# Two-layer block: FFN-gated recurrence, then single-head attention gated by channel mixing

A Trainium2 kernel in raw Bass for eight cores, and a series of changes to it. Each change is traced through the code, then its result is given.

Each core handles one batch element of 2048 tokens in two halves of 1024. The first layer normalises tokens, runs gate, up and down projections, and scans a gated recurrence on VectorE; the second builds a token-shift channel mix and softmax attention, and adds their product to the residual. TensorE accumulates in eight PSUM banks, handed out by `bank()` except for banks 0 to 5 in the attention loop, ScalarE and VectorE empty them, and weights stream through an eight-slot ring at `WR` in the one large SBUF tensor `S`. Order between engines comes from semaphores: `Line.did` adds 1 for each counted instruction, `dma` adds 16, and `Line.after` waits for the counts in the tokens it is given. On `DVE` and `ACT`, `own` also makes every `after` wait for that engine's own latest count.

## The inputs

The reference program's inputs, by name, type and shape, before any split over the cores:

~~~text
L0_attn_x: float32 [8, 2048, 1024]
L0_attn_Wz: float32 [1024, 1024]
L0_attn_bz: float32 [1024]
L0_attn_Wh: float32 [1024, 1024]
L0_attn_bh: float32 [1024]
L0_ffn_w_gate: int32 [3072, 1024]
L0_ffn_w_up: int32 [3072, 1024]
L0_ffn_w_down: int32 [1024, 3072]
L1_attn_W_qkv: float32 [3072, 1024]
L1_ffn_W_r: float32 [1024, 1024]
L1_ffn_W_k: float32 [1024, 1024]
L1_ffn_W_v: float32 [1024, 1024]
L1_ffn_mu_r: float32 [1024]
L1_ffn_mu_k: float32 [1024]
~~~

## The kernel

This version passes the check below.

~~~python
import collections
import contextlib
import numpy as np
import ml_dtypes
import concourse.bass as bass
import concourse.mybir as mybir
from concourse.bass_utils import run_bass_kernel_spmd
F32 = mybir.dt.float32
BF16 = mybir.dt.bfloat16
I32 = mybir.dt.int32
AF = mybir.ActivationFunctionType
ALU = mybir.AluOpType
AX = mybir.AxisListType
D, T, H = 1024, 2048, 3072
HT = 1024
SP = 512
NC8, NM, NT = 8, 24, 16
QSCALE = float(D) ** -0.5
FSCALE = 1.0 / (127.0 * 127.0)
EPS_LN = 1e-5
EPS_A = 1e-8
XN = 0
HB = XN + 16384
X1 = HB + 24576
XRK = X1 + 16384
TMP = XRK + 16384
WR = TMP + 8192
ZZ = WR + 8192
ST = ZZ + 10240
MD = ST + 2048
COLS = MD + 1024
KACT, WQ, WK = HB, HB + 8192, HB + 16384
PT0, PB = HB, HB + 16384
XRH, XKH = (XRK, X1), (XRK + 8192, X1 + 8192)
WD = ZZ
HS = ZZ + 6144
GG = HS + 2048
AQK = ZZ
class Sem:
    def __init__(self, h, name):
        self.h, self.name, self.n = h, name, 0
class Line:
    def __init__(self, eng, sem=None, own=False):
        self.eng, self.sem, self.own, self.seen = eng, sem, own, {}
    def after(self, *toks):
        if self.own:
            toks += ((self.sem, self.sem.n),)
        for t in toks:
            if t is not None and t[1] > self.seen.get(t[0].name, 0):
                self.eng.wait_ge(t[0].h, t[1])
                self.seen[t[0].name] = t[1]
    def did(self, ins):
        ins.then_inc(self.sem.h, 1)
        self.sem.n += 1
        return (self.sem, self.sem.n)
def build_program():
    nc = bass.Bass("TRN2", target_bir_lowering=False)
    te, ve, se = nc.tensor, nc.vector, nc.scalar
    def din(name, shape, dt):
        return nc.dram_tensor(name, shape, dt, kind="ExternalInput").ap()
    xt = din("xt", [D, T], F32)
    xk = din("xtok", [T, D], F32)
    wz = din("wz", [NC8, 128, D], F32)
    wh = din("wh", [NC8, 128, D], F32)
    cb = din("cb", [128, 32], F32)
    wg = din("wg", [NM, 128, D], I32)
    wu = din("wu", [NM, 128, D], I32)
    wd = din("wd", [NC8, 128, H], I32)
    wqn = din("wqn", [NC8, 128, D], F32)
    wkn = din("wkn", [NC8, 128, D], F32)
    wvt = din("wvt", [NC8, 128, D], F32)
    wr = din("wr", [NC8, 128, D], F32)
    wk = din("wk", [NC8, 128, D], F32)
    wv = din("wv", [NC8, 128, D], F32)
    onesd = din("onesd", [128, 128], BF16)
    identd = din("identd", [128, 128], BF16)
    out = nc.dram_tensor("out", [D, T], F32, kind="ExternalOutput").ap()
    x1s = nc.dram_tensor("x1s", [NC8, 128, T], F32, kind="Internal").ap()
    gs = nc.dram_tensor("gs", [NC8, 128, T], BF16, kind="Internal").ap()
    es = contextlib.ExitStack()
    S = es.enter_context(nc.sbuf_tensor("S", [128, COLS], BF16))
    ones = es.enter_context(nc.sbuf_tensor("ones", [128, 128], BF16))
    ident = es.enter_context(nc.sbuf_tensor("ident", [128, 128], BF16))
    CB = es.enter_context(nc.sbuf_tensor("CB", [128, 64], F32))
    BN = es.enter_context(nc.sbuf_tensor("BN", [128, 16 * 12], F32))
    MV = es.enter_context(nc.sbuf_tensor("MV", [128, 64], F32))
    DG = es.enter_context(nc.sbuf_tensor("DG", [128, 256], BF16))
    PS = es.enter_context(nc.psum_tensor("PS", [128, 4096], F32))
    def bf(col, n):
        return S[:, col:col + n]
    def fp(col, n):
        return S[:, col:col + 2 * n].bitcast(F32)
    def sem(name):
        return Sem(es.enter_context(nc.semaphore(name)), name)
    def sems(name, n):
        return [sem(f"{name}{i}") for i in range(n)]
    PE, DVE, ACT = Line(te, sem("s_pe")), Line(ve, sem("s_dve"), True), Line(se, sem("s_act"), True)
    POOL, SYN = Line(nc.gpsimd), Line(nc.sync)
    def dma(line, dst, src, s):
        line.eng.dma_start(dst, src).then_inc(s.h, 16)
        s.n += 16
        return (s, s.n)
    bank_free = [None] * 8
    ring = collections.deque(range(8))
    def bank():
        b = ring[0]
        ring.rotate(-1)
        PE.after(bank_free[b])
        return b
    def ps(b, n=512):
        return PS[:, b * 512:b * 512 + n]
    def psb(b):
        return PS[:, b * 512:(b + 1) * 512].bitcast(BF16)
    def mms(dst, pairs):
        n = len(pairs)
        for i, (l, r) in enumerate(pairs):
            ins = te.matmul(dst, l, r, start=(i == 0), stop=(i == n - 1))
        return PE.did(ins)
    def mul(o, a, b):
        return DVE.did(ve.tensor_mul(o, a, b))
    def chunks(ap, c):
        return ap.rearrange("p (c j) -> p c j", c=c)
    wseq = []
    w_sem = sems("s_w", 8)
    w_free = [None] * 8
    w_tok = []
    def w_load():
        k = len(w_tok)
        if k < len(wseq):
            POOL.after(w_free[k % 8])
            w_tok.append(dma(POOL, bf(WR + (k % 8) * 1024, 1024), wseq[k], w_sem[k % 8]))
    def w_done(k, tok):
        w_free[k % 8] = tok
        w_load()
    def w_tile(k, c):
        return S[:, WR + (k % 8) * 1024 + c * 128:WR + (k % 8) * 1024 + (c + 1) * 128]
    for h in range(2):
        for m in range(NM):
            wseq += [wg[m], wu[m]]
        for e in range(NC8):
            wseq += [wz[e], wh[e]]
    for h in range(2):
        wseq += [wk[o] for o in range(NC8)]
        for o in range(NC8):
            wseq += [wv[o], wr[o]]
    wpos = 0
    d_sem = sems("s_d", 2)
    d_free = [None, None]
    d_tok = []
    def d_load():
        k = len(d_tok)
        if k < 16:
            POOL.after(d_free[k % 2])
            d_tok.append(dma(POOL, bf(WD + (k % 2) * 3072, 3072), wd[k % 8], d_sem[k % 2]))
    with es:
        c_sem = sem("s_c")
        for dst, src in ((CB[:, 0:32], cb), (ones[:], onesd), (ident[:], identd)):
            c_tok = dma(SYN, dst, src, c_sem)
        NBZ, BH, MUR, MUK, EPS = 32, 8, 16, 24, 40
        xk_sem = sems("s_xk", 8)
        def x_tile(i):
            return fp(X1 + (i % 8) * 2048, 1024)
        xk_tok = [dma(SYN, x_tile(i), xk[i * 128:(i + 1) * 128, :], xk_sem[i]) for i in range(8)]
        for _ in range(8):
            w_load()
        d_load()
        d_load()
        eps_tok = DVE.did(ve.memset(CB[:, EPS:EPS + 1], EPS_LN))
        DVE.after(c_tok)
        nbz_tok = DVE.did(ve.tensor_scalar(CB[:, NBZ:NBZ + 8], CB[:, 0:8], -1.0, None, ALU.mult))
        ACT.after(eps_tok, nbz_tok)
        PE.after(c_tok)
        ln0_tok = {}
        xn_tok = {}
        xnb_free = [None] * 4
        xfree = {}
        def ln0_stats(i):
            DVE.after(xk_tok[i])
            x = x_tile(i)
            b = BN[:, i * 12:i * 12 + 12]
            DVE.did(ve.bn_stats(b[:, 0:6], x[:, 0:512]))
            t = DVE.did(ve.bn_stats(b[:, 6:12], x[:, 512:1024]))
            DVE.after(t)
            ln0_tok[i] = DVE.did(ve.bn_aggr(MV[:, i * 2:i * 2 + 2], b))
        def ln0_rstd(i, n=1):
            var = MV[:, i * 2:(i + n) * 2].rearrange("p (t k) -> p t k", k=2)[:, :, 1:2]
            rs = MV[:, 32 + i:32 + i + n].rearrange("p (t k) -> p t k", k=1)
            ACT.after(ln0_tok[i + n - 1])
            t = ACT.did(se.activation(rs, var, AF.Ln, bias=CB[:, EPS:EPS + 1]))
            ACT.after(t)
            t = ACT.did(se.activation(rs, rs, AF.Exp, scale=-0.5))
            for q in range(i, i + n):
                ln0_tok[q] = t
        def ln0_norm(i):
            xb = bf(XRK + (i % 4) * 1024, 1024)
            DVE.after(ln0_tok[i], xnb_free[i % 4])
            t = DVE.did(ve.tensor_scalar(xb, x_tile(i), MV[:, i * 2:i * 2 + 1], MV[:, 32 + i:33 + i],
                                         ALU.subtract, ALU.mult))
            ln0_tok[i] = t
            xfree[i] = t
            if i + 8 < NT:
                SYN.after(t)
                xk_tok.append(dma(SYN, x_tile(i + 8), xk[(i + 8) * 128:(i + 9) * 128, :], xk_sem[i]))
        def ln0_transpose(i):
            xb = bf(XRK + (i % 4) * 1024, 1024)
            PE.after(ln0_tok[i])
            b = bank()
            for c in range(NC8):
                ins = te.transpose(psb(b)[:, c * 128:(c + 1) * 128], xb[:, c * 128:(c + 1) * 128], ident[:])
            t = PE.did(ins)
            xnb_free[i % 4] = t
            h, off = i // 8, (i % 8) * 128
            dst = chunks(bf(XN + h * 8192, 8192), 8)[:, :, off:off + 128]
            ACT.after(t)
            t = ACT.did(se.activation(dst, chunks(psb(b), 8), AF.Identity))
            bank_free[b] = t
            xn_tok[i] = t
        for i in range(8):
            ln0_stats(i)
            ln0_rstd(i)
            ln0_norm(i)
            if i < 4:
                ln0_transpose(i)
        late0 = collections.deque()
        for i in range(8, NT, 4):
            late0.append(lambda i=i: [ln0_stats(q) for q in range(i, i + 4)])
            late0.append(lambda i=i: (ln0_rstd(i, 4), [ln0_norm(q) for q in range(i, i + 4)]))
            late0.append(lambda: None)
            late0.append(lambda i=i: [ln0_transpose(q) for q in range(i, i + 2)])
            late0.append(lambda i=i: [ln0_transpose(q) for q in range(i + 2, i + 4)])
        hs_free = collections.deque([None] * 4)
        hs_slot = collections.deque(range(4))
        h_tok = {}
        def xn_span(h, c, s):
            return S[:, XN + h * 8192 + c * 1024 + s * 512:XN + h * 8192 + c * 1024 + (s + 1) * 512]
        def gate_up(h, m, s, k):
            PE.after(w_tok[k])
            bg = bank()
            mm = mms(ps(bg), [(w_tile(k, c), xn_span(h, c, s)) for c in range(NC8)])
            q = hs_slot[0]
            hs_slot.rotate(-1)
            sil = bf(HS + q * 512, 512)
            ACT.after(mm, hs_free.popleft())
            at = ACT.did(se.activation(sil, ps(bg), AF.Silu, scale=1.0 / 127.0))
            bank_free[bg] = at
            PE.after(w_tok[k + 1])
            bu = bank()
            mm = mms(ps(bu), [(w_tile(k + 1, c), xn_span(h, c, s)) for c in range(NC8)])
            DVE.after(mm, at)
            vt = mul(bf(HB + m * 1024 + s * 512, 512), sil, ps(bu))
            bank_free[bu] = vt
            hs_free.append(vt)
            h_tok[m, s] = vt
            return mm
        x1_sem = sems("s_x1", 8)
        xs_sem = sems("s_xs", 8)
        x_tok, xs_tok, x1_tok = {}, {}, {}
        g_free = [None, None]
        mix_free = [None, None]
        scan_tok = {}
        CAR = 48
        def x_load(h, e):
            x_tok[h, e] = dma(SYN, fp(X1 + e * 2048, 1024), xt[e * 128:(e + 1) * 128, h * HT:(h + 1) * HT], x1_sem[e])
        def down_mix(h, e, kd, k):
            gslot = GG + (e % 2) * 1024
            PE.after(d_tok[kd])
            gt = None
            for s in range(2):
                b = bank()
                if e == 0:
                    PE.after(h_tok[NM - 1, s])
                mm = mms(ps(b), [(S[:, WD + (kd % 2) * 3072 + m * 128:WD + (kd % 2) * 3072 + (m + 1) * 128],
                                  bf(HB + m * 1024 + s * 512, 512)) for m in range(NM)])
                ACT.after(mm, g_free[e % 2])
                gt = ACT.did(se.activation(bf(gslot + s * 512, 512), ps(b), AF.Silu, scale=FSCALE))
                bank_free[b] = gt
            d_free[kd % 2] = mm
            d_load()
            av = fp(TMP + (e % 2) * 4096, 1024)
            zv = fp(TMP + (e % 2) * 4096 + 2048, 1024)
            PE.after(w_tok[k], w_tok[k + 1])
            for s in range(2):
                c0 = slice(s * 512, (s + 1) * 512)
                b = bank()
                mm = mms(ps(b), [(w_tile(k, c), xn_span(h, c, s)) for c in range(NC8)])
                ACT.after(mm, mix_free[e % 2])
                at = ACT.did(se.activation(av[:, c0], ps(b), AF.Sigmoid, scale=-1.0, bias=CB[:, NBZ + e:NBZ + e + 1]))
                bank_free[b] = at
                b = bank()
                mm = mms(ps(b), [(w_tile(k + 1, c), xn_span(h, c, s)) for c in range(NC8)])
                DVE.after(at)
                zt = DVE.did(ve.tensor_scalar(zv[:, c0], av[:, c0], 1.0, -1.0, ALU.subtract, ALU.mult))
                DVE.after(zt, mm)
                bt = DVE.did(ve.scalar_tensor_tensor(zv[:, c0], ps(b), CB[:, BH + e:BH + e + 1], zv[:, c0],
                                                     ALU.add, ALU.mult))
                bank_free[b] = bt
            w_done(k, mm)
            w_done(k + 1, mm)
            t = DVE.did(ve.tensor_scalar(av, av, EPS_A, None, ALU.add))
            DVE.after(t, bt, scan_tok.get(e))
            init = 0.0 if h == 0 else CB[:, CAR + e:CAR + e + 1]
            t = DVE.did(ve.tensor_tensor_scan(zv, av, zv, init, ALU.mult, ALU.add))
            DVE.after(t)
            if h == 0:
                scan_tok[e] = DVE.did(ve.tensor_copy(CB[:, CAR + e:CAR + e + 1], zv[:, 1023:1024]))
            DVE.after(gt)
            t = mul(zv, zv, bf(gslot, 1024))
            g_free[e % 2] = t
            DVE.after(t, x_tok[h, e])
            x1v = fp(X1 + e * 2048, 1024)
            t = DVE.did(ve.tensor_add(x1v, zv, x1v))
            mix_free[e % 2] = t
            x1_tok[h, e] = t
            SYN.after(t)
            xs_tok[h, e] = dma(SYN, x1s[e, :, h * HT:(h + 1) * HT], x1v, xs_sem[e])
            return mm
        mub, rstd = fp(ST, 512), fp(ST + 1024, 512)
        xn1_tok = {}
        xrk_tok = {}
        def ln1_steps(h, xn_ready):
            XR, XK = XRH[h], XKH[h]
            steps = []
            st = {}
            for s in range(2):
                xv = chunks(fp(X1, 8192), 8)[:, :, s * 512:(s + 1) * 512]
                xb = bf(TMP, 4096)
                sq = bf(TMP + 4096, 4096)
                def cast(xv=xv, xb=xb, sq=sq):
                    DVE.after(x1_tok[h, 7], st.get("tmp"))
                    st["xb"] = DVE.did(ve.tensor_copy(chunks(xb, 8), xv))
                    ACT.after(x1_tok[h, 7], st.get("tmp"))
                    st["sq"] = ACT.did(se.activation(chunks(sq, 8), xv, AF.Square))
                def sums(xb=xb, sq=sq):
                    PE.after(st["xb"])
                    st["bx"] = bank()
                    st["mx"] = mms(ps(st["bx"]), [(ones[:], xb[:, c * 512:(c + 1) * 512]) for c in range(NC8)])
                    PE.after(st["sq"])
                    st["bq"] = bank()
                    st["mq"] = mms(ps(st["bq"]), [(ones[:], sq[:, c * 512:(c + 1) * 512]) for c in range(NC8)])
                def stat():
                    DVE.after(st["mx"], st.get("aff"))
                    t = DVE.did(ve.tensor_scalar(mub, ps(st["bx"]), 1.0 / D, None, ALU.mult))
                    bank_free[st["bx"]] = t
                    DVE.after(t)
                    t = mul(rstd, mub, mub)
                    DVE.after(t, st["mq"])
                    t = DVE.did(ve.scalar_tensor_tensor(rstd, ps(st["bq"]), 1.0 / D, rstd, ALU.mult, ALU.subtract))
                    bank_free[st["bq"]] = t
                    ACT.after(t)
                    t = ACT.did(se.activation(rstd, rstd, AF.Ln, bias=CB[:, EPS:EPS + 1]))
                    ACT.after(t)
                    st["rstd"] = ACT.did(se.activation(rstd, rstd, AF.Exp, scale=-0.5))
                def affine(q, s=s):
                    xq = chunks(fp(X1 + q * 8192, 4096), 4)[:, :, s * 512:(s + 1) * 512]
                    tq = chunks(fp(TMP + q * 4096, 2048), 4)
                    mb = bass.broadcast_tensor_aps(xq, mub.rearrange("p (c j) -> p c j", c=1))[1]
                    rb = bass.broadcast_tensor_aps(xq, rstd.rearrange("p (c j) -> p c j", c=1))[1]
                    dst = chunks(bf(XN + h * 8192 + q * 4096, 4096), 4)[:, :, s * 512:(s + 1) * 512]
                    DVE.after(st["mq"])
                    t = DVE.did(ve.tensor_sub(tq, xq, mb))
                    DVE.after(t, st["rstd"], xn_ready)
                    t = mul(dst, tq, rb)
                    st["tmp"] = st["aff"] = t
                    xn1_tok[h, s] = t
                steps += [cast, lambda: None, sums, stat, lambda: affine(0), lambda: affine(1)]
                steps[-2] = lambda affine=affine: affine(0)
                steps[-1] = lambda affine=affine: affine(1)
            def edge():
                xf = chunks(bf(XN + h * 8192, 8192), 8)[:, :, 0:1]
                DVE.after(xn1_tok[h, 0], xn1_tok[h, 1])
                if h == 1:
                    DVE.after(*[xs_tok[1, e] for e in range(NC8)])
                dst = [chunks(bf(o, 8192), 8)[:, :, 0:1] for o in (XR, XK)]
                mus = [CB[:, o:o + 8].rearrange("p (c j) -> p c j", c=8) for o in (MUR, MUK)]
                if h == 0:
                    for o, mu in zip(dst, mus):
                        mul(o, xf, mu)
                else:
                    pv = chunks(bf(XN, 8192), 8)[:, :, 1023:1024]
                    df = chunks(bf(MD + 1016, 8), 8)
                    t = DVE.did(ve.tensor_sub(df, xf, pv))
                    DVE.after(t)
                    for o, mu in zip(dst, mus):
                        t = mul(o, df, mu)
                        DVE.after(t)
                        DVE.did(ve.tensor_add(o, o, pv))
            def mix(c, part):
                lo, hi = (1, 512) if part == 0 else (512, 1024)
                base = XN + h * 8192 + c * 1024
                x, p = S[:, base + lo:base + hi], S[:, base + lo - 1:base + hi - 1]
                df = S[:, MD:MD + hi - lo]
                DVE.after(xn1_tok[h, part], st.get("md"))
                t = DVE.did(ve.tensor_sub(df, x, p))
                DVE.after(t)
                DVE.did(ve.scalar_tensor_tensor(S[:, XR + c * 1024 + lo:XR + c * 1024 + hi], df,
                                                CB[:, MUR + c:MUR + c + 1], p, ALU.mult, ALU.add))
                t = DVE.did(ve.scalar_tensor_tensor(S[:, XK + c * 1024 + lo:XK + c * 1024 + hi], df,
                                                    CB[:, MUK + c:MUK + c + 1], p, ALU.mult, ALU.add))
                st["md"] = t
                xrk_tok[h, part] = t
            steps.append(edge)
            for part in range(2):
                for c in range(0, NC8, 2):
                    steps.append(lambda c=c, part=part: (mix(c, part), mix(c + 1, part)))
            return collections.deque(steps)
        def step(queue, n=1):
            for _ in range(n):
                if queue:
                    queue.popleft()()
        pe_tok = None
        late1 = None
        for h in range(2):
            order = [(m, s) for m in range(NM) for s in range(2)]
            if h == 0:
                order = [(m, 0) for m in range(3)] + [(m, 1) for m in range(3)] + order[6:]
            for n, (m, s) in enumerate(order):
                k = wpos + 2 * m
                if h == 0 and n == 1:
                    for i in range(4, 8):
                        ln0_transpose(i)
                if m == 0:
                    for i in range(8 * h + 4 * s, 8 * h + 4 * s + 4):
                        PE.after(xn_tok[i])
                mm = gate_up(h, m, s, k)
                if s == 1:
                    w_done(k, mm)
                    w_done(k + 1, mm)
                    if h == 0 and m >= 3:
                        step(late0)
                    elif h == 1:
                        step(late1)
                if h == 0 and not late0 and not x_tok:
                    SYN.after(*xfree.values())
                    for e in range(NC8):
                        x_load(0, e)
                if h == 1 and s == 1 and not late1 and (1, 0) not in x_tok:
                    for e in range(NC8):
                        SYN.after(xs_tok[0, e], xn1_tok[0, 1])
                        x_load(1, e)
            step(late1 if h else late0, 99)
            wpos += 2 * NM
            for e in range(NC8):
                pe_tok = down_mix(h, e, h * 8 + e, wpos + 2 * e)
            wpos += 2 * NC8
            late1 = ln1_steps(h, pe_tok)
            l0_tok = pe_tok
        f_sem = sem("s_fold")
        wvt_sem = sem("s_wvt")
        kt_slot = collections.deque(range(2))
        RS, TS, SG, GO = GG, HS, GG + 1024, ZZ
        r_free = [None] * 2
        t_free = [None] * 2
        go_sem = sems("s_go", 4)
        go_tok = [None] * 4
        g_tok = {}
        kact_tok = {}
        rk_free = [None, None]
        sg_free = None
        ng = 0
        wvt_tok = None
        POOL.after(l0_tok)
        for c in range(NC8):
            dma(POOL, bf(WQ + c * 1024, 1024), wqn[c], f_sem)
            fold_tok = dma(POOL, bf(WK + c * 1024, 1024), wkn[c], f_sem)
        for h in range(2):
            XR, XK = XRH[h], XKH[h]
            for o in range(NC8):
                k = wpos + o
                PE.after(w_tok[k])
                for s in range(2):
                    PE.after(xrk_tok[h, s])
                    b = bank()
                    mm = mms(ps(b), [(w_tile(k, c), S[:, XK + c * 1024 + s * 512:XK + c * 1024 + (s + 1) * 512])
                                     for c in range(NC8)])
                    rt = bf(HS + s * 512, 512)
                    ACT.after(mm, rk_free[s], *t_free)
                    at = ACT.did(se.activation(rt, ps(b), AF.Relu))
                    bank_free[b] = at
                    DVE.after(at)
                    rk_free[s] = kact_tok[s] = mul(bf(KACT + o * 1024 + s * 512, 512), rt, rt)
                w_done(k, mm)
                if h == 0:
                    step(late1)
            wpos += NC8
            for o in range(NC8):
                k = wpos + 2 * o
                PE.after(w_tok[k], w_tok[k + 1])
                bk, vm = [], []
                for s in range(2):
                    PE.after(kact_tok[s])
                    b = bank()
                    vm.append(mms(ps(b), [(w_tile(k, c), S[:, KACT + c * 1024 + s * 512:KACT + c * 1024 + (s + 1) * 512])
                                          for c in range(NC8)]))
                    bk.append(b)
                rtok = []
                for s in range(2):
                    b = bank()
                    mm = mms(ps(b), [(w_tile(k + 1, c), S[:, XR + c * 1024 + s * 512:XR + c * 1024 + (s + 1) * 512])
                                     for c in range(NC8)])
                    ACT.after(mm, r_free[s], *rk_free)
                    rtok.append(ACT.did(se.activation(bf(RS + s * 512, 512), ps(b), AF.Sigmoid)))
                    bank_free[b] = rtok[s]
                w_done(k, mm)
                w_done(k + 1, mm)
                tt = []
                for s in range(2):
                    tv = fp(HS + s * 1024, 512)
                    DVE.after(rtok[s], vm[s], t_free[s])
                    t = mul(tv, bf(RS + s * 512, 512), ps(bk[s]))
                    r_free[s] = bank_free[bk[s]] = t
                    tt.append(t)
                for s in range(2):
                    tv = fp(HS + s * 1024, 512)
                    sg = bf(SG + s * 512, 512)
                    ACT.after(tt[s], t_free[s])
                    at = ACT.did(se.activation(sg, tv, AF.Sigmoid))
                    gq = ng % 4
                    gv = bf(GO + gq * 512, 512)
                    DVE.after(at, go_tok[gq])
                    t_free[s] = mul(gv, tv, sg)
                    SYN.after(t_free[s])
                    go_tok[gq] = dma(SYN, gs[o, :, h * HT + s * SP:h * HT + (s + 1) * SP], gv, go_sem[gq])
                    g_tok[o, h, s] = go_tok[gq]
                    ng += 1
                if h == 0:
                    step(late1, 2)
                    if not late1 and wvt_tok is None:
                        POOL.after(xn1_tok[1, 1])
                        for c in range(NC8):
                            wvt_tok = dma(POOL, bf(TMP + c * 1024, 1024), wvt[c], wvt_sem)
            wpos += 2 * NC8
            rk_pe = mm
        PE.after(fold_tok)
        aq_tok = None
        for c in range(NC8):
            for hf in range(2):
                b = bank()
                mm = mms(ps(b), [(S[:, WQ + e * 1024 + c * 128:WQ + e * 1024 + (c + 1) * 128],
                                  S[:, WK + e * 1024 + hf * 512:WK + e * 1024 + (hf + 1) * 512]) for e in range(NC8)])
                ACT.after(mm, *t_free, *go_tok)
                aq_tok = ACT.did(se.activation(bf(AQK + c * 1024 + hf * 512, 512), ps(b), AF.Identity))
                bank_free[b] = aq_tok
        fold_pe = mm
        VV, YY = X1, XRK
        v_tok = {}
        y_tok = {}
        def xn_tile(tt, c):
            col = XN + (tt // 8) * 8192 + c * 1024 + (tt % 8) * 128
            return S[:, col:col + 128]
        def v_unit(tt, hf):
            PE.after(wvt_tok)
            b = bank()
            mm = mms(ps(b), [(xn_tile(tt, c), S[:, TMP + c * 1024 + hf * 512:TMP + c * 1024 + (hf + 1) * 512])
                             for c in range(NC8)])
            DVE.after(mm, *[xs_tok[1, e] for e in range(NC8)])
            v_tok[tt, hf] = DVE.did(ve.tensor_copy(bf(VV + tt * 1024 + hf * 512, 512), ps(b)))
            bank_free[b] = v_tok[tt, hf]
        def y_unit(e, q):
            PE.after(aq_tok)
            b = bank()
            mm = mms(ps(b), [(S[:, AQK + c * 1024 + e * 128:AQK + c * 1024 + (e + 1) * 128], xn_span(q // 2, c, q % 2))
                             for c in range(NC8)])
            DVE.after(mm)
            y_tok[e, q] = DVE.did(ve.tensor_copy(bf(YY + e * 2048 + q * 512, 512), ps(b)))
            bank_free[b] = y_tok[e, q]
        vq = collections.deque((tt, hf) for tt in range(NT) for hf in range(2))
        for _ in range(8):
            v_unit(*vq.popleft())
        for e in range(NC8):
            y_unit(e, 0)
        ring = collections.deque([6, 7])
        s_free = list(bank_free[0:4])
        p_free = [bank_free[4], bank_free[5]]
        pb_free = [None] * 4
        pt_tok = {}
        pt_free = [None, None]
        XC, GC, RB = WR, WR + 4096, WR + 6144
        OUTC = [ZZ + 8192, ZZ + 9216, ST, ST + 1024]
        xc_sem, gc_sem, o_sem = sems("s_xc", 4), sems("s_gc", 4), sems("s_o", 4)
        xc_tok, gc_tok, o_tok = {}, {}, {}
        fin_free = [None] * 4
        rb_tok = {}
        rbuf_free = [None, None]
        dg_free = [None]
        def fin_load(n):
            q, dc = n // 8, n % 8
            SYN.after(fin_free[n % 4], rk_pe, xs_tok[0, dc], xs_tok[1, dc], g_tok[dc, q // 2, q % 2])
            xc_tok[n] = dma(SYN, fp(XC + (n % 4) * 1024, 512), x1s[dc, :, q * 512:(q + 1) * 512], xc_sem[n % 4])
            gc_tok[n] = dma(SYN, bf(GC + (n % 4) * 512, 512), gs[dc, :, q * 512:(q + 1) * 512], gc_sem[n % 4])
        for n in range(4):
            fin_load(n)
        def mx(j, i):
            return CB[:, 56 + (j % 2) * 4 + i:57 + (j % 2) * 4 + i]
        exp_tok = {}
        def scores(j):
            for e in range(NC8):
                PE.after(y_tok[e, j // 4])
            PE.after(*s_free)
            t = []
            for sp in range(4):
                mm = mms(ps(sp), [(S[:, YY + c * 2048 + j * 128:YY + c * 2048 + (j + 1) * 128],
                                   xn_span(sp // 2, c, sp % 2)) for c in range(NC8)])
                if sp % 2:
                    DVE.after(mm, exp_tok.get(j - 2))
                    t.append(DVE.did(ve.reduce_max(mx(j, sp // 2), PS[:, (sp - 1) * 512:(sp + 1) * 512], axis=AX.X)))
            DVE.after(*t)
            t = DVE.did(ve.tensor_scalar(mx(j, 2), mx(j, 0), mx(j, 1), -QSCALE, ALU.max, ALU.mult))
            ACT.after(t, pb_free[j % 4], fold_pe)
            exp_tok[j] = ACT.did(se.activation(bf(PB + (j % 4) * 2048, 2048), PS[:, 0:2048], AF.Exp, scale=QSCALE,
                                               bias=mx(j, 2), accum_out=mx(j, 3)))
            s_free[:] = [exp_tok[j]]
        def p_transpose(j):
            q, i = j // 4, j % 4
            pb = bf(PB + (j % 4) * 2048, 2048)
            dst = chunks(bf(PT0 + (q % 2) * 8192, 8192), 16)
            PE.after(exp_tok[j])
            for g in range(2):
                PE.after(p_free[g])
                for tt in range(8):
                    ins = te.transpose(psb(4 + g)[:, tt * 128:(tt + 1) * 128],
                                       pb[:, (g * 8 + tt) * 128:(g * 8 + tt + 1) * 128], ident[:])
                t = PE.did(ins)
                DVE.after(t, pt_free[q % 2], fold_pe)
                p_free[g] = DVE.did(ve.tensor_copy(dst[:, g * 8:(g + 1) * 8, i * 128:(i + 1) * 128], chunks(psb(4 + g), 8)))
                pt_tok[j, g] = p_free[g]
            pb_free[j % 4] = t
        dg_tok = {}
        def recip(j):
            q, i = j // 4, j % 4
            DVE.after(exp_tok[j])
            rc = CB[:, 42 + (j % 4):43 + (j % 4)]
            t = DVE.did(ve.reciprocal(rc, mx(j, 3)))
            DVE.after(t, dg_free[0])
            t = DVE.did(ve.tensor_scalar(DG[:, 0:128], ident[:], rc, None, ALU.mult))
            DVE.after(t)
            dg_tok[j] = DVE.did(ve.scalar_tensor_tensor(DG[:, 128:256], ident[:], rc, DG[:, 0:128],
                                                        ALU.mult, ALU.subtract))
        def spread(j):
            q, i = j // 4, j % 4
            b = bank()
            PE.after(dg_tok[j])
            te.matmul(PS[:, b * 512:b * 512 + 128], ones[:], DG[:, 0:128], start=True, stop=False)
            mm = PE.did(te.matmul(PS[:, b * 512:b * 512 + 128], ones[:], DG[:, 128:256], start=False, stop=True))
            dg_free[0] = mm
            DVE.after(mm, rbuf_free[q % 2])
            rb_tok[q] = DVE.did(ve.tensor_copy(fp(RB + (q % 2) * 1024 + i * 256, 128), PS[:, b * 512:b * 512 + 128]))
            bank_free[b] = rb_tok[q]
        def av_unit(q, dc):
            for tt in range(NT):
                PE.after(v_tok[tt, dc // 4])
            for j in range(4 * q, 4 * q + 4):
                PE.after(pt_tok[j, 0], pt_tok[j, 1])
            b = bank()
            mm = mms(ps(b), [(S[:, VV + tt * 1024 + dc * 128:VV + tt * 1024 + (dc + 1) * 128],
                              bf(PT0 + (q % 2) * 8192 + tt * 512, 512)) for tt in range(NT)])
            pt_free[q % 2] = mm
            n = q * 8 + dc
            ov = fp(OUTC[n % 4], 512)
            DVE.after(mm, rb_tok[q], o_tok.get(n - 4))
            t = mul(ov, ps(b), fp(RB + (q % 2) * 1024, 512))
            bank_free[b] = t
            rbuf_free[q % 2] = t
            DVE.after(t, gc_tok[n])
            t = mul(ov, ov, bf(GC + (n % 4) * 512, 512))
            DVE.after(t, xc_tok[n])
            t = DVE.did(ve.tensor_add(ov, ov, fp(XC + (n % 4) * 1024, 512)))
            fin_free[n % 4] = t
            SYN.after(t)
            o_tok[n] = dma(SYN, out[dc * 128:(dc + 1) * 128, q * 512:(q + 1) * 512], ov, o_sem[n % 4])
            if n + 4 < 32:
                fin_load(n + 4)
        for j in range(NT):
            q, i = j // 4, j % 4
            scores(j)
            if j:
                spread(j - 1)
            if q == 0:
                for _ in range(6):
                    v_unit(*vq.popleft())
            else:
                av_unit(q - 1, 2 * i)
                av_unit(q - 1, 2 * i + 1)
            if q < 3:
                y_unit(2 * i, q + 1)
                y_unit(2 * i + 1, q + 1)
            recip(j)
            p_transpose(j)
        spread(NT - 1)
        for dc in range(NC8):
            av_unit(3, dc)
        SYN.after(*[o_tok[n] for n in range(28, 32)])
    return nc
def pack_w(W, nM, nK):
    W = np.asarray(W)
    W4 = W.reshape(nM, 128, nK, 128)
    return np.ascontiguousarray(W4.transpose(0, 3, 2, 1)).reshape(nM, 128, nK * 128)
def cols(v):
    return np.asarray(v, np.float32).reshape(NC8, 128).T
def make_weight_inputs(L0_attn_Wz, L0_attn_bz, L0_attn_Wh, L0_attn_bh,
                       L0_ffn_w_gate, L0_ffn_w_up, L0_ffn_w_down, L1_attn_W_qkv,
                       L1_ffn_W_r, L1_ffn_W_k, L1_ffn_W_v, L1_ffn_mu_r,
                       L1_ffn_mu_k):
    d = {}
    d["wz"] = pack_w(np.asarray(L0_attn_Wz, np.float32), NC8, NC8)
    d["wh"] = pack_w(np.asarray(L0_attn_Wh, np.float32), NC8, NC8)
    d["cb"] = np.ascontiguousarray(np.concatenate(
        [cols(L0_attn_bz), cols(L0_attn_bh), cols(L1_ffn_mu_r), cols(L1_ffn_mu_k)], axis=1))
    d["wg"] = pack_w(np.asarray(L0_ffn_w_gate, np.int32), NM, NC8)
    d["wu"] = pack_w(np.asarray(L0_ffn_w_up, np.int32), NM, NC8)
    d["wd"] = pack_w(np.asarray(L0_ffn_w_down, np.int32), NC8, NM)
    qkv = np.asarray(L1_attn_W_qkv, np.float32)
    d["wqn"] = np.ascontiguousarray(qkv[0:D].reshape(NC8, 128, D))
    d["wkn"] = np.ascontiguousarray(qkv[D:2 * D].reshape(NC8, 128, D))
    d["wvt"] = np.ascontiguousarray(qkv[2 * D:3 * D].T.reshape(NC8, 128, D))
    d["wr"] = pack_w(np.asarray(L1_ffn_W_r, np.float32), NC8, NC8)
    d["wk"] = pack_w(np.asarray(L1_ffn_W_k, np.float32), NC8, NC8)
    d["wv"] = pack_w(np.asarray(L1_ffn_W_v, np.float32), NC8, NC8)
    d["onesd"] = np.ones((128, 128), dtype=ml_dtypes.bfloat16)
    d["identd"] = np.eye(128, dtype=ml_dtypes.bfloat16)
    return d
def kernel(L0_attn_x, L0_attn_Wz, L0_attn_bz, L0_attn_Wh, L0_attn_bh,
           L0_ffn_w_gate, L0_ffn_w_up, L0_ffn_w_down, L1_attn_W_qkv,
           L1_ffn_W_r, L1_ffn_W_k, L1_ffn_W_v, L1_ffn_mu_r, L1_ffn_mu_k):
    x = np.asarray(L0_attn_x, np.float32)
    B = x.shape[0]
    assert B == 8
    base = make_weight_inputs(L0_attn_Wz, L0_attn_bz, L0_attn_Wh, L0_attn_bh,
                              L0_ffn_w_gate, L0_ffn_w_up, L0_ffn_w_down,
                              L1_attn_W_qkv, L1_ffn_W_r, L1_ffn_W_k, L1_ffn_W_v,
                              L1_ffn_mu_r, L1_ffn_mu_k)
    in_maps = []
    for c in range(B):
        m = dict(base)
        m["xt"] = np.ascontiguousarray(x[c].T)
        m["xtok"] = np.ascontiguousarray(x[c])
        in_maps.append(m)
    nc = build_program()
    res = run_bass_kernel_spmd(nc, in_maps, core_ids=list(range(8)))
    outs = [np.ascontiguousarray(np.asarray(r["out"]).T) for r in res.results]
    return np.stack(outs, axis=0).astype(np.float32)
~~~

## The check

Each version is built for the chip and then run in the instruction-level simulator with its race detector on. The run must end, and the outputs must be finite and agree with the reference within bounds. A version can fail by a data race (a PSUM bank conflict among them), a semaphore race, a deadlock, NaN or inf, wrong values, a read of memory that it has not written, or a refusal by the build. The simulator fills memory that was never written with NaN and refuses most reads of bytes that still belong to an earlier tile.

## Change 1, to the kernel above

~~~diff
--- before.py
+++ after.py
@@ -624,7 +624,6 @@
                 p_free[g] = DVE.did(ve.tensor_copy(dst[:, g * 8:(g + 1) * 8, i * 128:(i + 1) * 128], chunks(psb(4 + g), 8)))
                 pt_tok[j, g] = p_free[g]
             pb_free[j % 4] = t
-        dg_tok = {}
         def recip(j):
             q, i = j // 4, j % 4
             DVE.after(exp_tok[j])
@@ -633,12 +632,9 @@
             DVE.after(t, dg_free[0])
             t = DVE.did(ve.tensor_scalar(DG[:, 0:128], ident[:], rc, None, ALU.mult))
             DVE.after(t)
-            dg_tok[j] = DVE.did(ve.scalar_tensor_tensor(DG[:, 128:256], ident[:], rc, DG[:, 0:128],
-                                                        ALU.mult, ALU.subtract))
-        def spread(j):
-            q, i = j // 4, j % 4
+            t = DVE.did(ve.scalar_tensor_tensor(DG[:, 128:256], ident[:], rc, DG[:, 0:128], ALU.mult, ALU.subtract))
             b = bank()
-            PE.after(dg_tok[j])
+            PE.after(t)
             te.matmul(PS[:, b * 512:b * 512 + 128], ones[:], DG[:, 0:128], start=True, stop=False)
             mm = PE.did(te.matmul(PS[:, b * 512:b * 512 + 128], ones[:], DG[:, 128:256], start=False, stop=True))
             dg_free[0] = mm
@@ -672,8 +668,6 @@
         for j in range(NT):
             q, i = j // 4, j % 4
             scores(j)
-            if j:
-                spread(j - 1)
             if q == 0:
                 for _ in range(6):
                     v_unit(*vq.popleft())
@@ -683,9 +677,8 @@
             if q < 3:
                 y_unit(2 * i, q + 1)
                 y_unit(2 * i + 1, q + 1)
+            p_transpose(j)
             recip(j)
-            p_transpose(j)
-        spread(NT - 1)
         for dc in range(NC8):
             av_unit(3, dc)
         SYN.after(*[o_tok[n] for n in range(28, 32)])
~~~

The change folds `spread` into `recip`, so the diagonal build, the two `ones` matmuls and the copy into `RB` run together, and calls `recip(j)` after `p_transpose(j)`. Two things are to be checked: whether both halves of `DG` stay unchanged until the matmuls of the same `j` have read them, and whether all four blocks of `RB` for `q` are written before `av_unit(q, dc)` reads them.

`DG[:, 0:128]` is written by the `tensor_scalar` of `recip` and `DG[:, 128:256]` by `scalar_tensor_tensor`; the two `ones[:]` matmuls read them. `PE.after(t)` waits for the second write's `s_dve` count, and since every DVE instruction adds 1, that count includes the first write. Only the second matmul increments `s_pe`, but the Trainium skill's page on TensorE states that matmuls complete in program order. The next call's `DVE.after(t, dg_free[0])` waits for that count before rewriting, so both halves stay fixed.

Block `i` of `RB` is written by `recip(j)` at the end of trip `j = 4*q + i`. `av_unit(q, dc)` is first called in trip `4*q + 4`, or after the loop for `q = 3`, and `rb_tok[q]` is then the fourth copy's token. Slot `q % 2` is refilled from trip `4*q + 8`; its eight readers stand in trips `4*q + 4` to `4*q + 7`, and `rbuf_free[q % 2]` holds the last. The moved `recip(j)` still reads `mx(j, 3)` ahead of `scores(j + 2)`, whose exponential waits for a later `s_dve` count.

Verdict: it passes the check.

Result: the version passed the check.

## Change 2, to the kernel above

~~~diff
--- before.py
+++ after.py
@@ -153,23 +153,29 @@
             POOL.after(d_free[k % 2])
             d_tok.append(dma(POOL, bf(WD + (k % 2) * 3072, 3072), wd[k % 8], d_sem[k % 2]))
     with es:
-        c_sem = sem("s_c")
-        for dst, src in ((CB[:, 0:32], cb), (ones[:], onesd), (ident[:], identd)):
-            c_tok = dma(SYN, dst, src, c_sem)
+        c_sem, i_sem = sem("s_c"), sem("s_i")
+        xk_sem = sems("s_xk", 8)
         NBZ, BH, MUR, MUK, EPS = 32, 8, 16, 24, 40
-        xk_sem = sems("s_xk", 8)
         def x_tile(i):
             return fp(X1 + (i % 8) * 2048, 1024)
-        xk_tok = [dma(SYN, x_tile(i), xk[i * 128:(i + 1) * 128, :], xk_sem[i]) for i in range(8)]
+        xk_tok = []
+        def xk_load(i):
+            xk_tok.append(dma(SYN, x_tile(i), xk[i * 128:(i + 1) * 128, :], xk_sem[i % 8]))
+        xk_load(0)
+        i_tok = dma(SYN, ident[:], identd, i_sem)
+        for i in range(1, 4):
+            xk_load(i)
+        c_tok = dma(SYN, CB[:, 0:32], cb, c_sem)
+        c_tok = dma(SYN, ones[:], onesd, c_sem)
+        POOL.after(xk_tok[2])
         for _ in range(8):
             w_load()
-        d_load()
-        d_load()
+        SYN.after(w_tok[1])
+        for i in range(4, 8):
+            xk_load(i)
         eps_tok = DVE.did(ve.memset(CB[:, EPS:EPS + 1], EPS_LN))
-        DVE.after(c_tok)
-        nbz_tok = DVE.did(ve.tensor_scalar(CB[:, NBZ:NBZ + 8], CB[:, 0:8], -1.0, None, ALU.mult))
-        ACT.after(eps_tok, nbz_tok)
-        PE.after(c_tok)
+        ACT.after(eps_tok)
+        PE.after(i_tok)
         ln0_tok = {}
         xn_tok = {}
         xnb_free = [None] * 4
@@ -200,7 +206,7 @@
             xfree[i] = t
             if i + 8 < NT:
                 SYN.after(t)
-                xk_tok.append(dma(SYN, x_tile(i + 8), xk[(i + 8) * 128:(i + 9) * 128, :], xk_sem[i]))
+                xk_load(i + 8)
         def ln0_transpose(i):
             xb = bf(XRK + (i % 4) * 1024, 1024)
             PE.after(ln0_tok[i])
@@ -215,12 +221,18 @@
             t = ACT.did(se.activation(dst, chunks(psb(b), 8), AF.Identity))
             bank_free[b] = t
             xn_tok[i] = t
-        for i in range(8):
+        for i in range(4):
             ln0_stats(i)
             ln0_rstd(i)
-            ln0_norm(i)
-            if i < 4:
-                ln0_transpose(i)
+            if i:
+                ln0_norm(i - 1)
+                ln0_transpose(i - 1)
+        ln0_norm(3)
+        ln0_transpose(3)
+        early0 = [lambda: (ln0_stats(4), ln0_stats(5)),
+                  lambda: (ln0_stats(6), ln0_stats(7), ln0_rstd(4, 4)),
+                  lambda: [ln0_norm(q) for q in range(4, 8)],
+                  lambda: [ln0_transpose(q) for q in range(4, 8)]]
         late0 = collections.deque()
         for i in range(8, NT, 4):
             late0.append(lambda i=i: [ln0_stats(q) for q in range(i, i + 4)])
@@ -412,20 +424,27 @@
         for h in range(2):
             order = [(m, s) for m in range(NM) for s in range(2)]
             if h == 0:
-                order = [(m, 0) for m in range(3)] + [(m, 1) for m in range(3)] + order[6:]
+                order = [(m, 0) for m in range(4)] + [(m, 1) for m in range(4)] + order[8:]
             for n, (m, s) in enumerate(order):
                 k = wpos + 2 * m
-                if h == 0 and n == 1:
-                    for i in range(4, 8):
-                        ln0_transpose(i)
                 if m == 0:
                     for i in range(8 * h + 4 * s, 8 * h + 4 * s + 4):
                         PE.after(xn_tok[i])
                 mm = gate_up(h, m, s, k)
+                if h == 0 and n < 4:
+                    early0[n]()
+                if h == 0 and n == 7:
+                    DVE.after(c_tok)
+                    nbz_tok = DVE.did(ve.tensor_scalar(CB[:, NBZ:NBZ + 8], CB[:, 0:8], -1.0, None, ALU.mult))
+                    ACT.after(nbz_tok)
+                    PE.after(c_tok)
+                    POOL.after(mm)
+                    d_load()
+                    d_load()
                 if s == 1:
                     w_done(k, mm)
                     w_done(k + 1, mm)
-                    if h == 0 and m >= 3:
+                    if h == 0 and m >= 4:
                         step(late0)
                     elif h == 1:
                         step(late1)
~~~

The change reorders the start-up loads, defers tiles 4 to 7 of the first normalisation into `early0`, and moves the `c_tok` waits, `NBZ` and the first `d_load` calls behind the eighth `gate_up`. Two things are to be checked: whether every reader of `CB[:, 0:32]`, `NBZ` and `ones` follows `c_tok` or `nbz_tok`, and whether `xn_tok[4]` to `xn_tok[7]` exist before `gate_up` reads their columns.

`s_c` receives 16 from each of two DMAs, so `c_tok` is 32 and needs both `CB[:, 0:32]` and `ones`. At `n == 7` DVE waits for it and computes `NBZ`, ACT waits for `nbz_tok`, and PE waits for `c_tok`. `BH`, `MUR` and `MUK` are read by DVE in `down_mix`, `edge` and `mix`, `NBZ` by ACT in `down_mix`, `ones` by PE in `sums` and `spread`. All are emitted later on queues that already hold the wait. Before that, of the constants only `EPS` and `ident` are read, under `eps_tok` and `i_tok`. DVE reads `ident` in `recip`, long after `DVE.after(mm, at)` in `gate_up` has waited for PE counts that follow `PE.after(i_tok)`.

The order starts with `(0, 0)` to `(3, 0)`, which read tiles 0 to 3, then `(0, 1)` to `(3, 1)`. `early0[3]` runs at `n == 3` and sets `xn_tok[4]` to `xn_tok[7]`; at `n == 4`, `m == 0` makes PE wait for them before columns 512 to 1023 are read.

These pairs use weight tiles 0 to 7, exactly eight slots, and `w_done` at `n == 4` loads tiles 8 and 9 before `(4, 0)`. `POOL` waits for `xk_tok[2]`, issued before `SYN` waits for `w_tok[1]`, so no circle closes.

Verdict: it passes the check.

Result: the version passed the check.

## Change 3, to the kernel above

This one passes the check and is taken as given; a later change starts from it.

~~~diff
--- before.py
+++ after.py
@@ -481,6 +481,7 @@
                 w_done(k, mm)
                 if h == 0:
                     step(late1)
+            xk_free = mm
             wpos += NC8
             for o in range(NC8):
                 k = wpos + 2 * o
@@ -528,6 +529,8 @@
                         POOL.after(xn1_tok[1, 1])
                         for c in range(NC8):
                             wvt_tok = dma(POOL, bf(TMP + c * 1024, 1024), wvt[c], wvt_sem)
+                    if o == 0:
+                        xrk_free = None
             wpos += 2 * NC8
             rk_pe = mm
         PE.after(fold_tok)
~~~

## Change 4, to the kernel above

~~~diff
--- before.py
+++ after.py
@@ -40,11 +40,9 @@
     def __init__(self, h, name):
         self.h, self.name, self.n = h, name, 0
 class Line:
-    def __init__(self, eng, sem=None, own=False):
-        self.eng, self.sem, self.own, self.seen = eng, sem, own, {}
+    def __init__(self, eng, sem=None):
+        self.eng, self.sem, self.seen = eng, sem, {}
     def after(self, *toks):
-        if self.own:
-            toks += ((self.sem, self.sem.n),)
         for t in toks:
             if t is not None and t[1] > self.seen.get(t[0].name, 0):
                 self.eng.wait_ge(t[0].h, t[1])
@@ -94,7 +92,7 @@
         return Sem(es.enter_context(nc.semaphore(name)), name)
     def sems(name, n):
         return [sem(f"{name}{i}") for i in range(n)]
-    PE, DVE, ACT = Line(te, sem("s_pe")), Line(ve, sem("s_dve"), True), Line(se, sem("s_act"), True)
+    PE, DVE, ACT = Line(te, sem("s_pe")), Line(ve, sem("s_dve")), Line(se, sem("s_act"))
     POOL, SYN = Line(nc.gpsimd), Line(nc.sync)
     def dma(line, dst, src, s):
         line.eng.dma_start(dst, src).then_inc(s.h, 16)
~~~

The change removes `own` from `Line`, so `DVE.after` and `ACT.after` wait only for the tokens passed to them. Two things are to be checked: whether each `DVE` or `ACT` read of its own engine's result, such as the mean in `MV`, is still ordered by tokens, and whether the copy of `zv[:, 1023:1024]` into `CB` is ordered before `mul(zv, zv, ...)` overwrites `zv`.

`bn_aggr` writes mean and variance into `MV`, and its DVE token goes to ACT in `ln0_rstd`. `Ln` and `Exp` follow with `ACT.after(t)` between them, and `ln0_tok[i]` becomes the `Exp` token that `ln0_norm` waits for, so the mean is ordered through ACT. In `down_mix` the dependent reads name tokens too: `DVE.after(zt, mm)`, `DVE.after(t, bt, scan_tok.get(e))`, and `DVE.after(t)` behind the scan.

With `h == 0` the copy then reads `zv[:, 1023:1024]` and its token goes into `scan_tok[e]`. Next come `DVE.after(gt)` and `mul(zv, zv, bf(gslot, 1024))`, which overwrites all 1024 columns. `gt` is the ACT token of the `Silu`, emitted before the scan, so it says nothing of the copy. `own` added the current `s_dve` count there, copy included. Without it the newest DVE count awaited is the scan's, one short.

VectorE's queue is strict FIFO, but the detector takes order between DVE instructions from semaphores, and this write over a read has none, starting at `e = 0`.

Verdict: it fails with a data race.

Result: the version failed with a data race.

~~~text
RaceCondition: Single-core race (core 0)
WRITE(S) without proper synchronization with prior op READ(S) which is DVE instruction #121, but this WRITE is only synchronized with DVE instructions through #120.
Prior Instruction I-1811 : DVE TensorCopy out=[dt.float32@CB_set+48:[[64, 128], [1, 1]]] in=[dt.float32@S_set+38911:[[51712, 128], [1, 1]]]  update:S[s_dve]++1
Current Instruction I-1812 : DVE TensorTensor out=[dt.float32@S_set+37888:[[51712, 128], [1, 1024]]] in=[dt.float32@S_set+37888:[[51712, 128], [1, 1024]], dt.bfloat16@S_set+98304:[[103424, 128], [1, 1024]]] op=AluOpType.mult  update:S[s_dve]++1
  Fil
~~~

## Change 5, on top of change 3

~~~diff
--- before.py
+++ after.py
@@ -31,7 +31,7 @@
 COLS = MD + 1024
 KACT, WQ, WK = HB, HB + 8192, HB + 16384
 PT0, PB = HB, HB + 16384
-XRH, XKH = (XRK, X1), (XRK + 8192, X1 + 8192)
+XR, XK = XRK, XRK + 8192
 WD = ZZ
 HS = ZZ + 6144
 GG = HS + 2048
@@ -317,8 +317,8 @@
         mub, rstd = fp(ST, 512), fp(ST + 1024, 512)
         xn1_tok = {}
         xrk_tok = {}
+        xrk_free = None
         def ln1_steps(h, xn_ready):
-            XR, XK = XRH[h], XKH[h]
             steps = []
             st = {}
             for s in range(2):
@@ -367,9 +367,7 @@
                 steps[-1] = lambda affine=affine: affine(1)
             def edge():
                 xf = chunks(bf(XN + h * 8192, 8192), 8)[:, :, 0:1]
-                DVE.after(xn1_tok[h, 0], xn1_tok[h, 1])
-                if h == 1:
-                    DVE.after(*[xs_tok[1, e] for e in range(NC8)])
+                DVE.after(xn1_tok[h, 0], xrk_free)
                 dst = [chunks(bf(o, 8192), 8)[:, :, 0:1] for o in (XR, XK)]
                 mus = [CB[:, o:o + 8].rearrange("p (c j) -> p c j", c=8) for o in (MUR, MUK)]
                 if h == 0:
@@ -389,7 +387,7 @@
                 base = XN + h * 8192 + c * 1024
                 x, p = S[:, base + lo:base + hi], S[:, base + lo - 1:base + hi - 1]
                 df = S[:, MD:MD + hi - lo]
-                DVE.after(xn1_tok[h, part], st.get("md"))
+                DVE.after(xn1_tok[h, part], st.get("md"), xrk_free)
                 t = DVE.did(ve.tensor_sub(df, x, p))
                 DVE.after(t)
                 DVE.did(ve.scalar_tensor_tensor(S[:, XR + c * 1024 + lo:XR + c * 1024 + hi], df,
@@ -463,7 +461,6 @@
             dma(POOL, bf(WQ + c * 1024, 1024), wqn[c], f_sem)
             fold_tok = dma(POOL, bf(WK + c * 1024, 1024), wkn[c], f_sem)
         for h in range(2):
-            XR, XK = XRH[h], XKH[h]
             for o in range(NC8):
                 k = wpos + o
                 PE.after(w_tok[k])
~~~

The change gives both halves one `XR` and one `XK` in the `XRK` region and replaces two waits in `edge` by `xrk_free`, which `mix` also waits on. Two things are to be checked: whether every `h == 0` matmul reading `XR` or `XK` precedes the `h == 1` writes of `edge` and `mix`, and whether `xn1_tok[h, 0]` alone covers what `edge` reads from `XN`.

`late1` for `h == 1` holds 21 steps: twelve for the statistics and `affine`, `edge` as the thirteenth, then eight pairs of `mix`. The `wk` loop of `h == 0` takes eight, and the next loop takes two per `o`, so `edge` is emitted at the end of `o = 2`. `XK` is safe: its `wk` matmuls precede those of `o = 2`, for which DVE has waited through `rtok`. The `wr` matmuls of `o = 3` to `7`, however, still read the first half's `XR`.

`edge` writes column 0 of every `XR` chunk with `mul(o, df, mu)`, and the `s = 0` matmuls read that column. `xrk_free` is assigned only `None`, so `edge` and `mix` wait for no later matmul. PE in `o = 3` and `o = 4` waits for weights, `kact_tok` and banks freed before `edge`, so it can read `XR` ahead of the write. In emitted order those matmuls would take the second half's values.

`xf` lies in the `s = 0` columns that `xn1_tok[h, 0]` covers. `pv` comes under the earlier `xn1_tok[0, 1]`, contained in the same rising `s_dve` count. That place holds; the unordered write into `XR` remains a race.

Verdict: it fails with a data race.

Result: the version failed with a data race.

~~~text
RaceCondition: Single-core race (core 0)
WRITE(S) without proper synchronization with prior op READ(S) which is PE instruction #3281, but this WRITE is only synchronized with PE instructions through #3232.
Prior Instruction I-6197 :  PE Matmult out=[dt.float32@PS_set+1024:[[4096, 128], [1, 512]]] in=[dt.bfloat16@S_set+57344:[[103424, 128], [1, 512]], dt.bfloat16@S_set+82944:[[103424, 128], [1, 128]]] start_tensor_calc=True stop_tensor_calc=False tile_size=(128, 128) tile_position=(0, 0) 
Current Instruction I-6067 : DVE TensorTensor out=[dt.bfloat16@S_set+57344:[[103424, 128], [1024, 8]]] in=[dt.bfloat16@S_set+103416:[[103424, 128], [1, 8]], dt.float32@CB_set+16:[[64, 128], [1, 8]]] op=AluOpType.mult  update:S[s_dve]++1
~~~
